# A change to a kernel

A Trainium2 kernel in raw Bass. Each change is traced through the code before it is run; then its result is given, and at the end why.

## The inputs

The reference program's inputs, by name, type and shape:

~~~text
x: float32 [4, 512, 256]
ctx_768: float32 [4, 64, 192]
L0_attn_Wq: float32 [256, 256]
L0_attn_Wk: float32 [256, 256]
L0_attn_Wv: float32 [256, 256]
L0_attn_Wo: float32 [256, 256]
L0_xattn_Wq: float32 [256, 1024]
L0_xattn_Wk: float32 [192, 1024]
L0_xattn_Wv: float32 [192, 1024]
L0_xattn_Wo: float32 [1024, 256]
L0_xattn_bo: float32 [256]
L0_ffn_router_w: float32 [8, 256]
L0_ffn_router_b: float32 [8]
L0_ffn_experts_inter: float32 [7, 256, 1024]
L0_ffn_experts_out: float32 [7, 1024, 256]
L1_attn_Wq: float32 [256, 256]
L1_attn_bq: float32 [256]
L1_attn_Wk: float32 [256, 256]
L1_attn_bk: float32 [256]
L1_attn_Wv: float32 [256, 256]
L1_attn_bv: float32 [256]
L1_attn_Wo: float32 [256, 256]
L1_attn_bo: float32 [256]
L1_xattn_Wq: float32 [256, 256]
L1_xattn_bq: float32 [256]
L1_xattn_Wkv: float32 [512, 192]
L1_xattn_bkv: float32 [512]
L1_xattn_Wo: float32 [256, 256]
L1_xattn_bo: float32 [256]
L1_ffn_wg: float32 [256, 8]
L1_ffn_w1: float32 [8, 256, 1024]
L1_ffn_b1: float32 [8, 1024]
L1_ffn_w2: float32 [8, 1024, 256]
L1_ffn_b2: float32 [8, 256]
L2_attn_W_in: float32 [1024, 256]
L2_attn_conv_w: float32 [512, 1, 4]
L2_attn_conv_b: float32 [512]
L2_attn_W_x: float32 [33, 512]
L2_attn_W_dt: float32 [512, 1]
L2_attn_b_dt: float32 [512]
L2_attn_A_log: float32 [16]
L2_attn_D_param: float32 [512]
L2_attn_W_out: float32 [256, 512]
L2_attn_ln_g: float32 [512]
L2_attn_ln_b: float32 [512]
L2_xattn_g_x: float32 [256]
L2_xattn_b_x: float32 [256]
L2_xattn_g_c: float32 [192]
L2_xattn_b_c: float32 [192]
L2_xattn_Wq: float32 [256, 1024]
L2_xattn_Wk: float32 [192, 1024]
L2_xattn_Wv: float32 [192, 1024]
L2_xattn_Wo: float32 [1024, 256]
L2_ffn_w_gate: float32 [768, 256]
L2_ffn_w_up: float32 [768, 256]
L2_ffn_w_down: float32 [256, 768]
L3_attn_A: float32 [64, 64]
L3_attn_B: float32 [64, 256]
L3_attn_C: float32 [256, 64]
L3_attn_gamma: float32 [256]
L3_attn_beta: float32 [256]
L3_xattn_Wq: float32 [256, 256]
L3_xattn_bq: float32 [256]
L3_xattn_Wk: float32 [192, 256]
L3_xattn_bk: float32 [256]
L3_xattn_Wv: float32 [192, 256]
L3_xattn_bv: float32 [256]
L3_xattn_Wo: float32 [256, 256]
L3_xattn_bo: float32 [256]
L3_ffn_w_gate: float32 [256, 8]
L3_ffn_w_expert: float32 [256, 256]
L3_ffn_b_expert: float32 [256]
~~~

## The kernel

This version passes the check below. Parts that the changes do not touch are left out, as marked.

~~~python
from contextlib import ExitStack
import concourse.bass as bass
from concourse import mybir
F32 = mybir.dt.float32
BF16 = mybir.dt.bfloat16
I32 = mybir.dt.int32
U32 = mybir.dt.uint32
ACT = mybir.ActivationFunctionType
ALU = mybir.AluOpType
AX = mybir.AxisListType.X
P = 128
BATCH, SEQ, DM = 4, 512, 256
TOK = BATCH * SEQ
TILES = TOK // P
QT = SEQ // P
KC = DM // P
HEADS = 16
BANK = 512
# ... lines 19 to 36 left out
    def sb(self, name, shape, dt=F32):
        return self.stack.enter_context(self.nc.sbuf_tensor(f"{self.prefix}_{name}", list(shape), dt))
    def ps(self, name, shape, dt=F32):
        return self.stack.enter_context(self.nc.psum_tensor(f"{self.prefix}_{name}", list(shape), dt))
    def sem(self, name):
        self.sems.append(self.nc.alloc_semaphore(f"{self.prefix}_{name}"))
        return self.sems[-1]
    def block(self):
        return self.nc.Block()
class Chain:
    def __init__(self, eng, sem, base=0):
        self.eng, self.sem, self.base, self.n = eng, sem, base, 0
    def step(self, ins):
        self.n += 1
        ins.then_inc(self.sem, 1)
        self.eng.wait_ge(self.sem, self.base + self.n)
def setup_constants(nc, S, c):
    c["ident"] = S.sb("ident", [P, P])
# ... lines 55 to 58 left out
        def _(pool):
            nc.gpsimd.memset(c["ident"][:], 0.0).then_inc(made, 1)
            nc.gpsimd.memset(c["ones"][:], 1.0).then_inc(made, 1)
            pool.wait_ge(made, 2)
            nc.gpsimd.affine_select(out=c["ident"][:], in_=c["ident"][:], compare_op=ALU.not_equal, fill=1.0,
                                    base=0, pattern=[[-1, P]], channel_multiplier=1).then_inc(made, 1)
            pool.wait_ge(made, 3)
def row_stats_to_affine(nc, ch, st, mean, rstd, tmp, half):
    ch.step(nc.vector.tensor_tensor(mean, st[:, :, 1], st[:, :, 4], ALU.add))
    ch.step(nc.vector.tensor_scalar(mean, mean, 0.5, None, ALU.mult))
    ch.step(nc.vector.tensor_tensor(tmp, st[:, :, 1], mean, ALU.subtract))
    ch.step(nc.vector.tensor_tensor(tmp, tmp, tmp, ALU.mult))
    ch.step(nc.vector.tensor_tensor(rstd, st[:, :, 2], st[:, :, 5], ALU.add))
    ch.step(nc.vector.tensor_scalar(rstd, rstd, 1.0 / (2 * half), LN_EPS, ALU.mult, ALU.add))
    ch.step(nc.vector.tensor_tensor(rstd, rstd, tmp, ALU.add))
# ... lines 74 to 76 left out
    def _(sp):
        for dst, src in loads[0::2]:
            sp.dma_start(dst, src).then_inc(loaded[0], 16)
        if loads:
            sp.wait_ge(loaded[0], 16 * len(loads[0::2]))
# ... lines 82 to 120 left out
            def _(pe):
                turn_blocks(nc, pe, groups, pt, c["ident"], loads, loaded, tr_ready, copied)
            @block.scalar
            def _(act):
                from_act(act)
                copy_blocks(act, nc.scalar.copy, groups, pt, tr_ready, copied[0], 0, 2)
                if loads[1::2]:
                    act.wait_ge(loaded[1], 16 * len(loads[1::2]))
            @block.vector
            def _(dve):
                copy_blocks(dve, nc.vector.tensor_copy, groups, pt, tr_ready, copied[1], 1, 2)
def normalise(nc, c, name, affine, loads, groups):
    x, xn, xnT, ident = c["x"], c["xn"], c["xnT"], c["ident"]
    rounds = 1 if affine is None else 2
    with Scope(nc, name) as S:
        st = S.sb("stats", [P, TILES, 6])
        mean, rstd, tmp = (S.sb(n, [P, TILES]) for n in ("mean", "rstd", "tmp"))
# ... lines 138 to 141 left out
        var_ready, std_ready, step = S.sem("var_ready"), S.sem("std_ready"), S.sem("step")
# ... lines 143 to 200 left out
HD = DM // HEADS
# ... lines 202 to 219 left out
def self_attention(nc, name, c, wts, given, window):
    x, xn, xnT = c["x"], c["xn"], c["xnT"]
# ... lines 222 to 230 left out
    WU = NU // QT
# ... lines 232 to 234 left out
    AT_NM, AT_TURN, AT_BACK, AT_Y, AT_LOAD = (1, 4, 6, 7, (3, 5)) if window else (3, 7, 11, 14, (8, 12))
    with Scope(nc, name) as S:
# ... lines 237 to 262 left out
        part = [S.sb(n, [P, 2 * KC, SEQ], BF16) for n in ("hi", "mid", "lo")]
# ... lines 264 to 278 left out
        A, B = Bank(S, "bank_a"), Bank(S, "bank_b")
# ... lines 280 to 295 left out
        with S.block() as block:
            @block.tensor
            def _(pe):
                def project(b, j):
                    bank, at = (A, 0) if j < KC else (B, 1)
                    qk_at[b, j] = bank, at, bank.take(pe)
                    for kc in range(KC):
                        ins = nc.tensor.matmul(m_ps[:, at, :], wqk[:, kc, j // KC, j % KC * P:(j % KC + 1) * P],
                                               xnT[:, kc, b * SEQ:(b + 1) * SEQ], start=kc == 0, stop=kc == KC - 1)
                    ins.then_inc(bank.ready, 1)
# ... lines 306 to 352 left out
                def weigh(n):
# ... lines 354 to 362 left out
                    q0, cols = (kt * P, prob_units[kt * WU][2]) if window else (0, SEQ)
# ... lines 364 to 373 left out
                        ins = nc.tensor.transpose(m_ps[:, 1, q * P:(q + 1) * P], o_raw[:, s % 2, q * P:(q + 1) * P], c["ident"][:])
# ... lines 375 to 380 left out
                            ins = nc.tensor.transpose(m_ps[:, at, q * P:(q + 1) * P], o_n[:, b % 2, q, k * P:(k + 1) * P], c["ident"][:])
# ... lines 382 to 410 left out
                for s in range(NG):
                    b, g = s // GROUPS, s % GROUPS
                    for i in range(NU):
# ... lines 414 to 427 left out
                        if i in AT_LOAD and b < 2:
                            half = AT_LOAD.index(i)
# ... lines 430 to 493 left out
                V.tensor_copy(identb[:], c["ident"][:]).then_inc(cleared, 1)
# ... lines 495 to 529 left out
            def _(act):
                E = nc.scalar
                def evacuate(b, j):
# ... lines 533 to 540 left out
                    scale = HD ** -0.5 if j < KC else 1.0
                    bias = bqk[:, j:j + 1] if given else 0.0
# ... lines 543 to 557 left out
                def copy_out(s):
                    act.wait_ge(pv_done, (s + 1) * QT)
                    if s >= 2:
                        act.wait_ge(B.ready, turn_at[s - 2])
                    E.copy(o_raw[:, s % 2, :], o_ps[:]).then_inc(o_copied, 1)
# ... lines 563 to 586 left out
            def _(pool):
                G = nc.gpsimd
# ... lines 589 to 687 left out
CT = CTOK // P
CK = ((0, P), (P, CD - P))
HK = HEADS * CTX
def cross_attention(nc, name, c, wts, dh, out_in=False, norm_ctx=False, clamp=None):
    x, xnT, ident, ones = c["x"], c["xnT"], c["ident"], c["ones"]
# ... lines 693 to 697 left out
    with Scope(nc, name) as S:
# ... lines 699 to 704 left out
        flag = S.sb("flag", [P, 1], I32) if guarded else None
        with Scope(nc, name + "p") as W:
# ... lines 707 to 727 left out
            with Scope(nc, name + "r") as R:
# ... lines 729 to 774 left out
                if norm_ctx:
                    st, mean, rstd, tmp = R.sb("st", [P, CT, 6]), R.sb("mean", [P, CT]), R.sb("rstd", [P, CT]), R.sb("tmp", [P, CT])
                    step, var_ready, std_ready = R.sem("step"), R.sem("var_ready"), R.sem("std_ready")
# ... lines 778 to 793 left out
                        def _(act):
                            act.wait_ge(var_ready, 1)
                            nc.scalar.activation(tmp[:], tmp[:], ACT.Sqrt).then_inc(std_ready, 1)
            if norm_ctx:
                prepare(nc, name + "c", c, [], turn_ctx)
            with Scope(nc, name + "k") as R:
                kv_ps = R.ps("kv_ps", [P, 4, BANK])
                kv_ready, kv_free = R.sem("kv_ready"), R.sem("kv_free")
                with R.block() as block:
# ... lines 803 to 812 left out
                    def _(dve):
                        for j in range(2 * NC):
                            n, cc = j // NC, j % NC
                            dve.wait_ge(kv_ready, j + 1)
                            scale = dh ** -0.5 if n == 0 else 1.0
# ... lines 818 to 844 left out
                    def _(pool):
                        for b in range(BATCH):
                            if b >= 2:
                                pool.wait_ge(vo_ready, b - 1)
                            diagonal(nc.gpsimd, b, 1).then_inc(v_diag_ready, 1)
# ... lines 850 to 908 left out
                            ch.step(v.tensor_reduce(sums[:, 2 * BATCH:], c["xn"][:].rearrange("p t n -> p (t n)"), AX, ALU.add))
# ... lines 910 to 930 left out
        t_ps = S.ps("t_ps", [P, HK])
# ... lines 932 to 954 left out
        def run(eng, program, if_nan=False):
# ... lines 956 to 961 left out
        with S.block() as block:
# ... lines 963 to 978 left out
            def _(pe):
                def program():
                    pe.sem_inc(pT_ready, 2)
                    def scores(b, q, t):
                        pe.wait_ge(x_staged, t + 1)
                        pe.wait_ge(shifted_ready, t + 1)
                        for half in range(2):
                            cols = bass.ts(half, BANK)
# ... lines 987 to 1088 left out
NE = 8
BIG = 1 << 20
def route(nc, S, name, c, gate_w, gate_b, transposed, choices, capacity, dropped_expert=None):
    xnT, ident, ones = c["xnT"], c["ident"], c["ones"]
    T3 = [P, TILES, NE]
    res = {n: [S.sb(f"{n}{j}", [P, TILES]) for j in range(choices)] for n in ("weight", "keep", "slot")}
    with Scope(nc, name) as R:
# ... lines 1096 to 1103 left out
        bias = None
        if gate_b is not None:
            bias = R.sb("bias", [P, NE])
# ... lines 1107 to 1116 left out
        before = R.sb("before", [P, P])
        lg_ready, shifted_ready, exp_ready, mask_ready, counts_ready, step, made = (R.sem(n) for n in (
            "lg_ready", "shifted_ready", "exp_ready", "mask_ready", "counts_ready", "step", "made"))
# ... lines 1120 to 1125 left out
            def _(pool):
                nc.gpsimd.iota(number[:], pattern=[[1, NE]], base=0, channel_multiplier=0,
                               allow_small_or_imprecise_dtypes=True).then_inc(made, 1)
                nc.gpsimd.memset(before[:], 1.0).then_inc(made, 1)
                pool.wait_ge(made, 2)
                nc.gpsimd.affine_select(out=before[:], in_=before[:], compare_op=ALU.is_ge, fill=0.0, base=-1,
                                        pattern=[[1, P]], channel_multiplier=-1).then_inc(made, 1)
# ... lines 1133 to 1145 left out
            def _(act):
                act.wait_ge(shifted_ready, 1)
                nc.scalar.activation(probs[:], logits[:], ACT.Exp).then_inc(exp_ready, 1)
# ... lines 1149 to 1219 left out
def gated_linear(nc, name, c, wts, capacity):
    x, xnT = c["x"], c["xnT"]
    with Scope(nc, name) as S:
# ... lines 1223 to 1227 left out
        scale, biased = S.sb("scale", [P, TILES]), S.sb("biased", [P, 2, DM])
        y_ready, y_read, step = S.sem("y_ready"), S.sem("y_read"), S.sem("step")
        with S.block() as block:
            @block.tensor
            def _(pe):
                for t in range(TILES):
                    if t >= 4:
                        pe.wait_ge(y_read, t - 3)
                    for k in range(KC):
                        ins = nc.tensor.matmul(y_ps[:, t % 4, 0:DM], xnT[:, k, t * P:(t + 1) * P], w[:, k, :], start=k == 0, stop=k == KC - 1)
                    ins.then_inc(y_ready, 1)
# ... lines 1239 to 1250 left out
def mixture(nc, name, c, wts, n_exp, choices, disp, eout, filled):
    x, xn, ident, ones = c["x"], c["xn"], c["ident"], c["ones"]
# ... lines 1253 to 1260 left out
    with Scope(nc, name) as S:
# ... lines 1262 to 1270 left out
        b1_sb = None if l0 else S.sb("b1", [P, NE, HC])
# ... lines 1272 to 1290 left out
        t_ps = S.ps("t_ps", [P, KC, cap])
# ... lines 1292 to 1305 left out
        with S.block() as block:
# ... lines 1307 to 1431 left out
            def _(act):
                def body(e, u, turn):
                    for m in range(0, HC, 2):
                        act.wait_ge(h_ready, e * HC + (m + 1))
                        bias = 0.0 if l0 else b1_sb[:, bass.ds(e, 1), m]
# ... lines 1437 to 1442 left out
def quantised_ffn(nc, name, c, wts):
    x, xn, xnT, ident, ones = c["x"], c["xn"], c["xnT"], c["ident"], c["ones"]
    FF = 768
    FC = FF // P
    QB = 32
    with Scope(nc, name) as S:
# ... lines 1449 to 1459 left out
            step = R.sem("step")
# ... lines 1461 to 1482 left out
        up, gate = S.sb("up", [P, FC, TOK]), S.sb("gate", [P, FC, TOK])
        scratch = xn[:].rearrange("p t n -> p (t n)").rearrange("p (u n) -> p u n", u=2)
        QN = 5
# ... lines 1486 to 1488 left out
        scale = S.sb("scale", [P, QN, 2])
# ... lines 1490 to 1493 left out
         y_ready, y_added) = (S.sem(n) for n in ("step", "peak_ready", "row_ps_ready", "row_ready", "all_ready", "x_quantised", "ff_ready",
                                                 "ff_copied", "rounded", "sig_ready", "o_ready", "y_ready", "y_added"))
# ... lines 1496 to 1613 left out
def state_space(nc, name, c, wts):
    x, xn, xnT, ident = c["x"], c["xn"], c["xnT"], c["ident"]
    NS = 64
    ROUNDS = 9
    with Scope(nc, name) as S:
# ... lines 1619 to 1626 left out
                def _(dve):
                    nc.vector.memset(bT[:], 0.0)
                    nc.vector.memset(pw[:], 0.0)
# ... lines 1630 to 1641 left out
        with S.block() as block:
# ... lines 1643 to 1670 left out
            def _(dve):
                dve.wait_ge(u_ready, 1)
                nc.vector.tensor_copy(X[:], u_ps[:]).then_inc(added, 1)
                for r in range(ROUNDS):
                    s = 1 << r
                    dve.wait_ge(u_ready, r + 2)
                    nc.vector.tensor_tensor(X[:, :, s:], X[:, :, s:], u_ps[:, :, 0:SEQ - s], ALU.add).then_inc(added, 1)
            @block.scalar
            def _(act):
                for r in range(ROUNDS - 1):
                    act.wait_ge(p_ready, r + 1)
                    nc.scalar.copy(pw[:, (r + 1) % 2], p_ps[:, :, 0:P]).then_inc(p_copied, 1)
                for t in range(TILES):
                    act.wait_ge(y_ready, t + 1)
                    nc.scalar.activation(xn[:, t, :], y_ps[:, t % 4, 0:DM], ACT.Gelu).then_inc(y_free, 1)
        st, mean, rstd, tmp = S.sb("st", [P, TILES, 6]), S.sb("mean", [P, TILES]), S.sb("rstd", [P, TILES]), S.sb("tmp", [P, TILES])
# ... lines 1687 to 1689 left out
        step, var_ready, std_ready = S.sem("step"), S.sem("var_ready"), S.sem("std_ready")
        with S.block() as block:
            @block.vector
            def _(dve):
# ... lines 1694 to 1698 left out
                v.tensor_copy(tmp[:], rstd[:]).then_inc(var_ready, 1)
                dve.wait_ge(std_ready, 1)
# ... lines 1701 to 1713 left out
            def _(act):
                act.wait_ge(var_ready, 1)
                nc.scalar.activation(tmp[:], tmp[:], ACT.Sqrt).then_inc(std_ready, 1)
def selective_scan(nc, name, c, wts):
    x, xn, xnT, ident, ones = c["x"], c["xn"], c["xnT"], c["ident"], c["ones"]
    DI, NST, TAPS = 512, 16, 4
    C4 = DI // P
    NX = 2 * NST + 1
    with Scope(nc, name) as S:
        winT = S.sb("winT", [P, KC, 2 * DI])
        wxT = S.sb("wxT", [P, C4, NX])
        woutT = S.sb("woutT", [P, C4, DM])
        cols = S.sb("cols", [P, 6, C4])
        conv_w = S.sb("conv_w", [P, C4, TAPS])
        A = S.sb("A", [P, NST])
        sel = S.sb("sel", [P, 2 * NST, P], BF16)
        hmax = S.sb("hmax", [P, BATCH * NST * 2 + 1])
        flag_f, flag = S.sb("flag_f", [P, 2]), S.sb("flag", [P, 1], I32)
        with Scope(nc, name + "w") as R:
            raw_in, raw_out, raw_x = R.sb("raw_in", [P, 8, DM]), R.sb("raw_out", [P, KC, DI]), R.sb("raw_x", [NX, DI])
            made, a_ready = R.sem("made"), R.sem("a_ready")
            loads = [(raw_in[:], wts["W_in"].rearrange("(t p) d -> p t d", p=P)), (raw_out[:], wts["W_out"].rearrange("(t p) d -> p t d", p=P)),
                     (raw_x[0:NX - 1], wts["W_x"][1:NX]), (raw_x[NX - 1:NX], wts["W_x"][0:1]),
                     (cols[:, 5, :], wts["W_dt"].rearrange("(c p) o -> p (c o)", p=P)),
                     (conv_w[:], wts["conv_w"].rearrange("(c p) o k -> p c (o k)", p=P)),
                     (A[:], wts["A_log"][None, :].to_broadcast([P, NST]))]
            for j, n in enumerate(("conv_b", "b_dt", "D_param", "ln_g", "ln_b")):
                loads.append((cols[:, j, :], wts[n].rearrange("(c p) -> p c", p=P)))
            jobs = [(winT[:, k, t * P:(t + 1) * P], raw_in[:, t, k * P:(k + 1) * P]) for t in range(8) for k in range(KC)]
            jobs += [(wxT[:, k, :], raw_x[:, k * P:(k + 1) * P]) for k in range(C4)]
            jobs += [(woutT[:, k, t * P:(t + 1) * P], raw_out[:, t, k * P:(k + 1) * P]) for t in range(KC) for k in range(C4)]
            with nc.allow_non_contiguous_dma(reason="per-channel vectors"):
                prepare(nc, name + "t", c, loads, jobs)
            with R.block() as block:
                @block.gpsimd
                def _(pool):
                    ch = Chain(pool, made)
                    ch.step(nc.gpsimd.memset(sel[:], 0.0))
                    for n in range(3):
                        ch.step(nc.gpsimd.affine_select(out=sel[:], in_=sel[:], compare_op=ALU.not_equal, fill=1.0, base=-2 * NST * n,
                                                        pattern=[[-1, 2 * NST], [0, P]], channel_multiplier=1))
                @block.vector
                def _(dve):
                    nc.vector.memset(hmax[:], 0.0)
                    nc.vector.tensor_scalar(A[:], A[:], 5.0, None, ALU.min).then_inc(a_ready, 1)
                    dve.wait_ge(a_ready, 2)
                    nc.vector.tensor_scalar(A[:], A[:], -1.0, None, ALU.mult)
                @block.scalar
                def _(act):
# ... lines 1763 to 1770 stand in the diff
        one_pass = dict(nc=nc, c=c, T=T, ps=(big, b_ps, c_ps), w=(winT, wxT, woutT, cols, conv_w, A, sel), hmax=hmax,
                        gate_dram=gate_dram, dims=(DI, NST, TAPS, C4, NX))
        with S.block() as block:
            @block.vector
            def _(dve):
                nc.vector.memset(T["xd3"][:], 0.0)
        with Scope(nc, name + "f") as F:
            scan_pass(F, name + "f", flag=None, **one_pass)
        with Scope(nc, name + "g") as F:
            step, summed, bad = F.sem("step"), F.sem("summed"), F.sem("bad")
            with F.block() as block:
                @block.vector
                def _(dve):
                    ch, v = Chain(dve, step), nc.vector
                    ch.step(v.tensor_reduce(flag_f[:, 0:1], A[:], AX, ALU.max, apply_absolute_value=True))
                    ch.step(v.tensor_scalar(flag_f[:, 0:1], flag_f[:, 0:1], 1.99, 1e35, ALU.is_gt, ALU.mult))
                    ch.step(v.tensor_copy(hmax[:, BATCH * NST * 2:], flag_f[:, 0:1]))
                    ch.step(v.tensor_reduce(flag_f[:, 0:1], hmax[:], AX, ALU.max))
                    v.tensor_scalar(flag_f[:, 1:2], flag_f[:, 0:1], EXP_70, None, ALU.is_gt).then_inc(bad, 1)
                    dve.wait_ge(summed, 1)
                    ch.step(v.tensor_scalar(flag[:], b_ps[:, 0, 0:1], 0.5, None, ALU.is_gt))
                @block.tensor
                def _(pe):
                    pe.wait_ge(bad, 1)
                    nc.tensor.matmul(b_ps[:, 0, 0:1], ones[:], flag_f[:, 1:2], start=True, stop=True).then_inc(summed, 1)
        with Scope(nc, name + "s") as F:
            scan_pass(F, name + "s", flag=flag, **one_pass)
        with S.block() as block:
            @block.vector
            def _(dve):
                nc.vector.tensor_tensor(x[:], x[:], xn[:], ALU.add)
def scan_pass(F, name, nc, c, T, ps, w, hmax, gate_dram, dims, flag):
    def run(eng, program):
        if flag is None:
            program()
# ... lines 1806 to 1812 stand in the diff
    xnT = c["xnT"]
    winT, wxT, woutT, cols, conv_w, A, sel = w
    big, b_ps, c_ps = ps
    DI, NST, TAPS, C4, NX = dims
    u, dt, xd, xd3 = T["u"], T["dt"], T["rs"][0:NX], T["xd3"]
    xc = T["h"][:].rearrange("p a c t -> p (a c t)")[:, 0:C4 * (SEQ + TAPS - 1)].rearrange("p (c t) -> p c t", c=C4)
    conv, gate, pre, softplus = T["w"][:, 0], T["w"][:, 1], T["dA"][:, 0], T["dA"][:, 1]
    CONV_B, B_DT, W_DT = 0, 1, 5
    NR = 2 * NST
    (xc_ready, z_ready, xc_read, z_done, z_stored, conv_ready, u_ready, xd_ready, xd_copied, split_done, dt_ps_ready, pre_ready, sp_ready,
     conv_step, split_step, dt_step, act_step, taken) = (G.sem(n) for n in (
         "xc_ready", "z_ready", "xc_read", "z_done", "z_stored", "conv_ready", "u_ready", "xd_ready", "xd_copied", "split_done",
         "dt_ps_ready", "pre_ready", "sp_ready", "conv_step", "split_step", "dt_step", "act_step", "taken"))
    def batches(eng, first, both, last):
        first(0)
        both(0)
        with eng.Fori(1, BATCH - 1) as b:
            both(b)
        last(BATCH - 1)
    with G.block() as block:
        @block.tensor
        def _(pe):
            def project(b, half):
                for m in range(half * C4, (half + 1) * C4):
                    if half:
                        pe.wait_ge(xc_read, b * C4 + (m - C4 + 1))
                    elif not (isinstance(b, int) and b == 0):
                        pe.wait_ge(z_done, b * C4 + (m - C4 + 1))
                    for k in range(KC):
                        ins = nc.tensor.matmul(big[:, m % C4, :], winT[:, k, m * P:(m + 1) * P], xnT[:, k, bass.ds(b * SEQ, SEQ)],
                                               start=k == 0, stop=k == KC - 1)
                    ins.then_inc(z_ready if half else xc_ready, 1)
# ... lines 1845 to 1849 left out
            def steps(b):
                pe.wait_ge(xd_copied, b + 1)
                pe.wait_ge(pre_ready, b + 1)
                nc.tensor.matmul(b_ps[:, 0, :], c["ones"][NX - 1:NX, :], xd[NX - 1:NX, :], start=True, stop=True).then_inc(dt_ps_ready, 1)
# ... lines 1854 to 1871 left out
        def _(dve):
            V = nc.vector
            def convolve(b, m):
                ch = Chain(dve, conv_step, b * (C4 * (TAPS - 1)) + m * (TAPS - 1))
                dve.wait_ge(xc_ready, b * C4 + (m + 1))
                V.tensor_copy(xc[:, m, TAPS - 1:], big[:, m, :]).then_inc(xc_read, 1)
# ... lines 1878 to 1899 left out
            def bias(b):
# ... lines 1901 to 1934 left out
        def _(act):
            E = nc.scalar
# ... lines 1937 to 1965 left out
        def _(sp):
            def program():
                with sp.Fori(0, BATCH) as b:
                    sp.wait_ge(z_done, b * C4 + C4)
                    sp.dma_start(gate_dram[bass.ds(b, 1)].rearrange("b p c t -> p (b c) t"), gate).then_inc(z_stored, 16)
                sp.wait_ge(z_stored, 16 * BATCH + 16)
            run(sp, program)
def scan_states(G, nc, c, T, ps, w, hmax, gate_dram, dims, exact, run):
    ident = c["ident"]
    winT, wxT, woutT, cols, conv_w, A, sel = w
    big, b_ps, c_ps = ps
    DI, NST, TAPS, C4, NX = dims
    u_all, dt_all, dtu, xd3, dA, wd, rs = (T[n] for n in ("u", "dt", "dtu", "xd3", "dA", "w", "rs"))
    h_all, c_sb = T["h"], c["xn"][:, 0:2 * SEQ // DM, :].rearrange("p a b -> p (a b)").rearrange("p (n t) -> p n t", t=SEQ)
    WIDE = [P, C4, SEQ]
    (brow_ready, crow_ready, w_ready, clipped, dA_ready, scan_done, h_ready, c_copied, hC_ready, acc_done, y_copied, dtu_ready, exact_step,
     aexp, taken) = (G.sem(n) for n in (
# ... lines 1983 to 1986 left out
    with G.block() as block:
        @block.tensor
        def _(pe):
            def program():
                pe.sem_inc(acc_done, 2)
                with pe.Fori(0, BATCH) as b:
                    xd_b = xd3[:, bass.ds(b, 1), :].rearrange("p b t -> p (b t)")
                    def b_row(n):
                        pe.wait_ge(w_ready, b * NST + (n + 1))
                        nc.tensor.matmul(b_ps[:, n % 2, :], sel[:, n, :], xd_b, start=True, stop=True).then_inc(brow_ready, 1)
                    def c_row(n):
                        pe.wait_ge(c_copied, b * NST + (n + 1))
                        nc.tensor.matmul(c_ps[:, n % 2, :], sel[:, NST + n, :], xd_b, start=True, stop=True).then_inc(crow_ready, 1)
# ... lines 2000 to 2003 left out
                    pe.wait_ge(y_copied, b + 1)
                    for n in range(NST):
# ... lines 2006 to 2009 left out
                        pe.wait_ge(hC_ready, b * NST + (n + 3))
                        for k in range(C4):
                            ins = nc.tensor.matmul(big[:, k, :], ident[:], dA[:, n % 3, k, :], start=n == 0, stop=n == NST - 1)
                        ins.then_inc(acc_done, 1)
            run(pe, program)
        @block.vector
        def _(dve):
            V = nc.vector
            def program():
                dve.sem_inc(w_ready, 2)
                with dve.Fori(0, BATCH) as b:
                    V.tensor_tensor(dtu[:], at(dt_all, b), at(u_all, b), ALU.mult).then_inc(dtu_ready, 1)
                    dve.wait_ge(dtu_ready, b + 1)
                    def drive(n):
                        dve.wait_ge(brow_ready, b * NST + (n + 1))
                        V.tensor_tensor(wd[:, n % 2], dtu[:], b_ps[:, n % 2, None, :].to_broadcast(WIDE), ALU.mult).then_inc(w_ready, 1)
                        dve.wait_ge(w_ready, b * NST + (n + 3))
                        V.tensor_scalar(wd[:, n % 2], wd[:, n % 2], 10.0, -10.0, ALU.min, ALU.max).then_inc(clipped, 1)
                    def scan(n):
                        dAn, wn, h = dA[:, n % 3], wd[:, n % 2], h_all[:, n % 2]
                        dve.wait_ge(clipped, b * NST + (n + 1))
                        dve.wait_ge(dA_ready, b * NST + (n + 1))
                        dve.wait_ge(hC_ready, b * NST + (n + 1))
# ... lines 2033 to 2036 left out
                        with dve.Fori(1, SEQ) as t:
                            st = Chain(dve, exact_step, (b * NST + n) * (3 * (SEQ - 1)) + (t - 1) * 3)
# ... lines 2039 to 2042 left out
                        V.tensor_copy(rs[:, 0:1], rs[:, 0:1]).then_inc(h_ready, 1)
# ... lines 2044 to 2050 left out
        def _(pool):
            def program():
                pool.sem_inc(hC_ready, 2)
                with pool.Fori(0, BATCH) as b:
                    for n in range(NST):
                        pool.wait_ge(c_copied, b * NST + (n + 3))
                        pool.wait_ge(h_ready, b * NST + (n + 1))
                        nc.gpsimd.tensor_tensor(dA[:, n % 3], h_all[:, n % 2], c_sb[:, n % 2, None, :].to_broadcast(WIDE),
                                                ALU.mult).then_inc(hC_ready, 1)
            run(pool, program)
        @block.scalar
        def _(act):
            E = nc.scalar
            def program():
                act.sem_inc(y_copied, 1)
                act.sem_inc(c_copied, 2)
                with act.Fori(0, BATCH) as b:
                    for n in range(NST):
                        act.wait_ge(acc_done, b * NST + (max(n - 2, 0) + 2))
                        act.sem_inc(taken, 1)
                        E.activation(dA[:, n % 3], at(dt_all, b), ACT.Exp, scale=A[:, n:n + 1]).then_inc(aexp, 1)
                        act.wait_ge(aexp, b * NST + (n + 1))
                        E.mul(dA[:, n % 3, :, 0], dA[:, n % 3, :, 0], 0.0).then_inc(dA_ready, 1)
                        act.wait_ge(crow_ready, b * NST + (n + 1))
                        act.wait_ge(hC_ready, b * NST + (n + 1))
                        E.copy(c_sb[:, n % 2, :], c_ps[:, n % 2, :]).then_inc(c_copied, 1)
                    act.wait_ge(dtu_ready, b + 1)
                    act.wait_ge(acc_done, b * NST + (NST + 2))
                    act.sem_inc(taken, 1)
                    E.copy(at(dt_all, b), big[:]).then_inc(y_copied, 1)
            run(act, program)
# ... lines 2082 to 2096 stand in the diff
            def b_row(i):
# ... lines 2098 to 2122 stand in the diff
            def drive(i):
                b = i // NST
                if i % NST == 0:
                    if b:
                        dve.wait_ge(w_ready, i)
# ... lines 2128 to 2186 stand in the diff
    big, b_ps, c_ps = ps
    DI, NST, TAPS, C4, NX = dims
    u_all, y_all, rs, sq, gate = T["u"], T["dt"], T["rs"], T["dA"][:, 0], T["w"]
    y_done = T["dA"][:, 1]
    D_PAR, LN_G, LN_B = 2, 3, 4
    WIDE = [P, C4, SEQ]
    (mean_ready, centred, sq_ready, var_ready, v_ready, std_ready, yf_ready, delta_ready, delta_copied, gate_in,
     dstep, taken) = (G.sem(n) for n in (
         "mean_ready", "centred", "sq_ready", "var_ready", "v_ready", "std_ready", "yf_ready", "delta_ready", "delta_copied",
         "gate_in", "dstep", "taken"))
    def at(a, b):
        return a[:, bass.ds(b, 1)].rearrange("p b c t -> p (b c) t")
    def batches(eng, first, both, last):
        first(0)
        with eng.Fori(0, BATCH - 2) as b:
            both(b)
        both(BATCH - 2)
        last(BATCH - 1)
    with G.block() as block:
        @block.tensor
        def _(pe):
            def mean(b):
                pe.wait_ge(centred, b + 1)
                for k in range(C4):
                    ins = nc.tensor.matmul(b_ps[:, 0, :], ones[:], y_all[:, bass.ds(b, 1), k, :].rearrange("p b t -> p (b t)"),
                                           start=k == 0, stop=k == C4 - 1)
                ins.then_inc(mean_ready, 1)
            def variance(b):
# ... lines 2215 to 2218 left out
                ins.then_inc(var_ready, 1)
            def project(b):
                pe.wait_ge(yf_ready, b + 1)
                for q in range(QT):
                    pe.wait_ge(delta_copied, b * QT + (q + 1))
                    for k in range(C4):
                        ins = nc.tensor.matmul(big[:, q, 0:DM], y_done[:, k, q * P:(q + 1) * P], woutT[:, k, :], start=k == 0, stop=k == C4 - 1)
                    ins.then_inc(delta_ready, 1)
# ... lines 2227 to 2240 left out
        def _(dve):
# ... lines 2242 to 2249 left out
            def finish(b):
                ch = Chain(dve, dstep, b * STEPS)
                dve.wait_ge(std_ready, b + 1)
                ch.step(V.reciprocal(rs[:], rs[:]))
                dve.wait_ge(delta_ready, b * QT + 1)
# ... lines 2255 to 2262 left out
                dve.wait_ge(gate_in, b * 16 + 16)
                V.tensor_tensor(y, y, gate[:, 0], ALU.mult).then_inc(yf_ready, 1)
            def variance(b):
                dve.wait_ge(var_ready, b + 1)
                V.tensor_scalar(rs[:], b_ps[:, 1, :], 1.0 / DI, LN_EPS, ALU.mult, ALU.add).then_inc(v_ready, 1)
# ... lines 2268 to 2274 left out
            def program():
                dve.sem_inc(v_ready, 1)
                dve.sem_inc(delta_ready, 1)
# ... lines 2278 to 2280 left out
        def _(act):
            E = nc.scalar
            def square(b):
                act.wait_ge(centred, b + 2)
                if not (isinstance(b, int) and b == 0):
                    act.wait_ge(var_ready, b)
                act.sem_inc(taken, 1)
                E.activation(sq, at(y_all, b), ACT.Square).then_inc(sq_ready, 1)
            def root(b):
                act.wait_ge(v_ready, b + 2)
                E.activation(rs[:], rs[:], ACT.Sqrt).then_inc(std_ready, 1)
            def copy_out(b):
                for q in range(QT):
                    act.wait_ge(delta_ready, b * QT + (q + 2))
                    E.copy(xn[:, b * QT + q, :], big[:, q, 0:DM]).then_inc(delta_copied, 1)
# ... lines 2296 to 2307 left out
        def _(sp):
            def program():
                sp.dma_start(gate[:, 0], gate_dram[0]).then_inc(gate_in, 16)
                with sp.Fori(1, BATCH) as b:
                    sp.wait_ge(yf_ready, b)
                    sp.dma_start(gate[:, 0], gate_dram[bass.ds(b, 1)].rearrange("b p c t -> p (b c) t")).then_inc(gate_in, 16)
            run(sp, program)
# ... lines 2315 to 2326 left out
        def _(dve):
            nc.vector.memset(zeros[:], 0.0).then_inc(zeroed, 1)
        @block.scalar
        def _(act):
            act.wait_ge(zeroed, 1)
            for n in range(2):
                disp, _, filled = c[f"moe{n}"]
                act.dma_start(disp.rearrange("(t p) d -> p t d", p=P),
                              zeros[:, None, :].to_broadcast([P, disp.shape[0] // P, DM])).then_inc(filled, 16)
# ... lines 2336 to 2343 left out
        c["xn"] = S.sb("xn", [P, TILES, DM])
# ... lines 2345 to 2353 left out
            def _(sp):
                for q in range(4):
                    sp.dma_start(c["x"][:, 4 * q:4 * q + 4, :], x_dram[:, 4 * q:4 * q + 4, :]).then_inc(x_loaded, 16)
                sp.wait_ge(x_loaded, 64)
# ... lines 2358 to 2396 left out
            def _(sp):
                for q in range(4):
                    sp.dma_start(out_dram[:, 4 * q:4 * q + 4, :], c["x"][:, 4 * q:4 * q + 4, :]).then_inc(x_stored, 16)
                sp.wait_ge(x_stored, 64)
                for n in range(2):
                    sp.wait_ge(c[f"moe{n}"][2], 16)
# ... lines 2403 to 2419 left out
~~~

## The check

Each version is built for the chip and then run in the instruction-level simulator with its race detector on. The run must end, and the outputs must be finite and agree with the reference within bounds. A version can fail by a data race, a semaphore race, a deadlock, NaN or inf, wrong values, a read of memory that it has not written, or a refusal by the build. The simulator fills memory that was never written with NaN and refuses most reads of bytes that still belong to an earlier tile.

## Change 1, to the kernel above

~~~diff
--- before.py
+++ after.py
@@ -1763,8 +1763,9 @@
                     act.wait_ge(a_ready, 1)
                     nc.scalar.activation(A[:], A[:], ACT.Exp).then_inc(a_ready, 1)
         T = {n: S.sb(n, shape) for n, shape in dict(
-            u=[P, BATCH, C4, SEQ], dt=[P, BATCH, C4, SEQ], dtu=[P, C4, SEQ], dA=[P, 3, C4, SEQ], w=[P, 2, C4, SEQ],
+            u=[P, BATCH, C4, SEQ], dt=[P, BATCH, C4, SEQ], dtu=[P, C4, SEQ], aw=[P, 5, C4, SEQ],
             h=[P, 2, C4, SEQ], rs=[P, SEQ]).items()}
+        T["dA"], T["w"] = T["aw"][:, 0:3], T["aw"][:, 3:5]
         T["xd3"] = S.sb("xd3", [P, BATCH, SEQ], BF16)
         gate_dram = nc.dram_tensor(f"{name}_gate", [BATCH, P, C4, SEQ], F32, kind="Internal").ap()
         big, b_ps, c_ps = S.ps("big", [P, 4, BANK]), S.ps("b_ps", [P, 2, BANK]), S.ps("c_ps", [P, 2, BANK])
@@ -1806,7 +1807,7 @@
             return
         with eng.If(eng.value_load(flag[0:1, 0:1], min_val=0, max_val=1) != 0):
             program()
-    for part, block in (("i", scan_inputs), ("r", scan_states if flag is not None else scan_fast), ("o", scan_outputs)):
+    for part, block in (("i", scan_inputs), ("r", scan_states if flag is not None else scan_fast), ("o", scan_outputs if flag is not None else scan_close)):
         with Scope(nc, name + part) as G:
             block(G, nc, c, T, ps, w, hmax, gate_dram, dims, flag is not None, run)
 def scan_inputs(G, nc, c, T, ps, w, hmax, gate_dram, dims, exact, run):
@@ -2082,15 +2083,21 @@
 def scan_fast(G, nc, c, T, ps, w, hmax, gate_dram, dims, exact, run):
     ident, xn = c["ident"], c["xn"]
     winT, wxT, woutT, cols, conv_w, A, sel = w
-    big, b_ps, c_ps = ps
+    acc, b_ps, t_ps = ps
     DI, NST, TAPS, C4, NX = dims
-    u_all, dt_all, dtu, xd3, dA, wd, h_all = (T[n] for n in ("u", "dt", "dtu", "xd3", "dA", "w", "h"))
-    c_sb = xn[:, 0:4, :].rearrange("p a b -> p (a b)").rearrange("p (n t) -> p n t", t=SEQ)
-    seen = xn[:, 4:8, :].rearrange("p a b -> p (a b)").rearrange("p (j c t) -> p j c t", j=2, c=C4)
+    u_all, dt_all, dtu, xd3, h_all = (T[n] for n in ("u", "dt", "dtu", "xd3", "h"))
+    dA, wd = T["aw"][:, 0:2], T["aw"][:, 2:5]
+    seen = xn[:, 0:4, :].rearrange("p a b -> p (a b)").rearrange("p (j c t) -> p j c t", j=2, c=C4)
+    hCT = xn[:, 8:16, :].rearrange("p a b -> p (a b)").rearrange("p (n t) -> p n t", t=DI)
     WIDE = [P, C4, SEQ]
     N = BATCH * NST
-    brow_ready, crow_ready, w_ready, clipped, dA_made, dA_ready, h_ready, c_copied, hC_ready, acc_done, y_copied, dtu_ready, checked = (G.sem(n) for n in (
-        "brow_ready", "crow_ready", "w_ready", "clipped", "dA_made", "dA_ready", "h_ready", "c_copied", "hC_ready", "acc_done", "y_copied", "dtu_ready", "checked"))
+    ct = G.sb("ct", [P, 2, QT, NST])
+    brow_ready, w_ready, clipped, dA_made, dA_ready, h_ready, t_ready, ct_ready, hC_ready, acc_done, y_copied, dtu_ready, checked = (G.sem(n) for n in (
+        "brow_ready", "w_ready", "clipped", "dA_made", "dA_ready", "h_ready", "t_ready", "ct_ready", "hC_ready", "acc_done", "y_copied", "dtu_ready", "checked"))
+    def turn_use(i, tb):
+        return QT * i + tb + i // NST + 1
+    def columns_use(b):
+        return QT * NST * b + b
     with G.block() as block:
         @block.tensor
         def _(pe):
@@ -2098,25 +2105,52 @@
                 if i >= 2:
                     pe.wait_ge(w_ready, i - 1)
                 nc.tensor.matmul(b_ps[:, i % 2, :], sel[:, i % NST, :], xd3[:, i // NST, :], start=True, stop=True).then_inc(brow_ready, 1)
-            def c_row(i):
-                if i >= 2:
-                    pe.wait_ge(c_copied, i - 1)
-                nc.tensor.matmul(c_ps[:, i % 2, :], sel[:, NST + i % NST, :], xd3[:, i // NST, :], start=True, stop=True).then_inc(crow_ready, 1)
+            def columns(b):
+                r = columns_use(b)
+                if b:
+                    pe.wait_ge(hC_ready, QT * NST * b - 1)
+                for tb in range(QT):
+                    for k in range(C4):
+                        ins = nc.tensor.matmul(t_ps[:, r % 2, tb * NST:(tb + 1) * NST], u_all[:, b, k, tb * P:(tb + 1) * P], wxT[:, k, NST:2 * NST],
+                                               start=k == 0, stop=k == C4 - 1)
+                ins.then_inc(t_ready, 1)
+            def turn(i, tb):
+                b, r = i // NST, turn_use(i, tb)
+                if i % NST == 0 and tb < 2:
+                    if tb == 1:
+                        pe.wait_ge(ct_ready, b + 1)
+                    elif b:
+                        pe.wait_ge(hC_ready, QT * i)
+                else:
+                    pe.wait_ge(hC_ready, QT * i + tb - 1)
+                pe.wait_ge(h_ready, i + 1)
+                for k in range(C4):
+                    ins = nc.tensor.transpose(t_ps[:, r % 2, k * P:(k + 1) * P], h_all[:, i % 2, k, tb * P:(tb + 1) * P], ident[:])
+                ins.then_inc(t_ready, 1)
+            def gather(i, tb):
+                n = i % NST
+                if n == 0 and i and tb == 0:
+                    pe.wait_ge(y_copied, i // NST)
+                pe.wait_ge(hC_ready, QT * i + tb + 1)
+                nc.tensor.matmul(acc[:, tb, :], ident[:], hCT[:, tb, :], start=n == 0, stop=n == NST - 1).then_inc(acc_done, 1)
             for i in range(2):
                 b_row(i)
-                c_row(i)
-            b_row(2)
             for i in range(N):
-                if i + 3 < N:
-                    b_row(i + 3)
                 if i + 2 < N:
-                    c_row(i + 2)
-                if i % NST == 0 and i:
-                    pe.wait_ge(y_copied, i // NST)
-                pe.wait_ge(hC_ready, i + 1)
-                for k in range(C4):
-                    ins = nc.tensor.matmul(big[:, k, :], ident[:], dA[:, i % 3, k, :], start=i % NST == 0, stop=i % NST == NST - 1)
-                ins.then_inc(acc_done, 1)
+                    b_row(i + 2)
+                if i % NST == 0:
+                    columns(i // NST)
+                turn(i, 0)
+                turn(i, 1)
+                if i:
+                    gather(i - 1, 2)
+                    gather(i - 1, 3)
+                turn(i, 2)
+                gather(i, 0)
+                turn(i, 3)
+                gather(i, 1)
+            gather(N - 1, 2)
+            gather(N - 1, 3)
         @block.vector
         def _(dve):
             V = nc.vector
@@ -2128,59 +2162,174 @@
                     V.tensor_tensor(dtu[:], dt_all[:, b], u_all[:, b], ALU.mult).then_inc(dtu_ready, 1)
                     dve.wait_ge(dtu_ready, b + 1)
                 dve.wait_ge(brow_ready, i + 1)
-                if i >= 2:
-                    dve.wait_ge(h_ready, i - 1)
-                V.tensor_tensor(wd[:, i % 2], dtu[:], b_ps[:, i % 2, None, :].to_broadcast(WIDE), ALU.mult).then_inc(w_ready, 1)
+                if i >= 3:
+                    dve.wait_ge(h_ready, i - 2)
+                V.tensor_tensor(wd[:, i % 3], dtu[:], b_ps[:, i % 2, None, :].to_broadcast(WIDE), ALU.mult).then_inc(w_ready, 1)
+            def clip(i):
                 dve.wait_ge(w_ready, i + 1)
-                V.tensor_scalar(wd[:, i % 2], wd[:, i % 2], 10.0, -10.0, ALU.min, ALU.max).then_inc(clipped, 1)
+                V.tensor_scalar(wd[:, i % 3], wd[:, i % 3], 10.0, -10.0, ALU.min, ALU.max).then_inc(clipped, 1)
             def scan(i):
                 dve.wait_ge(clipped, i + 1)
                 dve.wait_ge(dA_ready, i + 1)
                 if i >= 2:
-                    dve.wait_ge(hC_ready, i - 1)
+                    dve.wait_ge(t_ready, turn_use(i - 2, QT - 1) + 1)
                     dve.wait_ge(checked, i - 1)
-                V.tensor_tensor_scan(out=h_all[:, i % 2].rearrange("p c t -> p (c t)"), data0=dA[:, i % 3].rearrange("p c t -> p (c t)"),
-                                     data1=wd[:, i % 2].rearrange("p c t -> p (c t)"), initial=0.0, op0=ALU.mult, op1=ALU.add).then_inc(h_ready, 1)
+                V.tensor_tensor_scan(out=h_all[:, i % 2].rearrange("p c t -> p (c t)"), data0=dA[:, i % 2].rearrange("p c t -> p (c t)"),
+                                     data1=wd[:, i % 3].rearrange("p c t -> p (c t)"), initial=0.0, op0=ALU.mult, op1=ALU.add).then_inc(h_ready, 1)
             drive(0)
+            drive(1)
+            clip(0)
             for i in range(N):
+                if i + 2 < N:
+                    drive(i + 2)
                 if i + 1 < N:
-                    drive(i + 1)
+                    clip(i + 1)
                 scan(i)
         @block.gpsimd
         def _(pool):
-            G_ = nc.gpsimd
             for i in range(N):
-                pool.wait_ge(c_copied, i + 1)
-                pool.wait_ge(h_ready, i + 1)
-                G_.tensor_tensor(dA[:, i % 3], h_all[:, i % 2], c_sb[:, i % 2, None, :].to_broadcast(WIDE), ALU.mult).then_inc(hC_ready, 1)
+                pool.wait_ge(dA_made, i + 1)
+                nc.gpsimd.memset(dA[:, i % 2, :, 0:1], 0.0).then_inc(dA_ready, 1)
         @block.scalar
         def _(act):
             E = nc.scalar
+            def decay(i):
+                b, n = i // NST, i % NST
+                if i >= 2:
+                    act.wait_ge(h_ready, i - 1)
+                E.activation(dA[:, i % 2], dt_all[:, b], ACT.Exp, scale=A[:, n:n + 1]).then_inc(dA_made, 1)
+            def weigh(i, tb):
+                b, n, r = i // NST, i % NST, turn_use(i, tb)
+                act.wait_ge(t_ready, r + 1)
+                if i:
+                    act.wait_ge(acc_done, QT * (i - 1) + tb + 1)
+                E.activation(hCT[:, tb, :], t_ps[:, r % 2, :], ACT.Copy, scale=ct[:, b % 2, tb, n:n + 1]).then_inc(hC_ready, 1)
             def check(i):
-                act.wait_ge(h_ready, i + 1)
                 if i:
                     act.wait_ge(checked, i)
                 E.activation(seen[:, 0], h_all[:, i % 2, :, 0:SEQ:4], ACT.Exp, accum_out=hmax[:, 2 * i:2 * i + 1])
                 E.activation(seen[:, 1], h_all[:, i % 2, :, 0:SEQ:4], ACT.Exp, scale=-1.0, accum_out=hmax[:, 2 * i + 1:2 * i + 2]).then_inc(checked, 1)
+            def copy_out(b):
+                act.wait_ge(acc_done, QT * NST * (b + 1))
+                act.wait_ge(dtu_ready, b + 1)
+                E.copy(dt_all[:, b], acc[:]).then_inc(y_copied, 1)
+            decay(0)
+            decay(1)
             for i in range(N):
-                b, n = i // NST, i % NST
-                if i >= 3:
-                    act.wait_ge(acc_done, i - 2)
-                if n == 2 and b:
-                    E.copy(dt_all[:, b - 1], big[:]).then_inc(y_copied, 1)
-                E.activation(dA[:, i % 3], dt_all[:, b], ACT.Exp, scale=A[:, n:n + 1]).then_inc(dA_made, 1)
-                act.wait_ge(dA_made, i + 1)
-                E.mul(dA[:, i % 3, :, 0], dA[:, i % 3, :, 0], 0.0).then_inc(dA_ready, 1)
-                act.wait_ge(crow_ready, i + 1)
-                if i >= 2:
-                    act.wait_ge(hC_ready, i - 1)
-                E.copy(c_sb[:, i % 2, :], c_ps[:, i % 2, :]).then_inc(c_copied, 1)
-                if i >= 2:
-                    check(i - 2)
-            check(N - 2)
-            check(N - 1)
-            act.wait_ge(acc_done, N)
-            E.copy(dt_all[:, BATCH - 1], big[:]).then_inc(y_copied, 1)
+                b = i // NST
+                if i % NST == 0:
+                    act.wait_ge(t_ready, columns_use(b) + 1)
+                    E.copy(ct[:, b % 2].rearrange("p q n -> p (q n)"), t_ps[:, columns_use(b) % 2, 0:QT * NST]).then_inc(ct_ready, 1)
+                    act.wait_ge(ct_ready, b + 1)
+                weigh(i, 0)
+                weigh(i, 1)
+                if i % NST == 0 and b:
+                    copy_out(b - 1)
+                if i + 2 < N:
+                    decay(i + 2)
+                weigh(i, 2)
+                weigh(i, 3)
+                check(i)
+            copy_out(BATCH - 1)
+def scan_close(G, nc, c, T, ps, w, hmax, gate_dram, dims, exact, run):
+    xn, ident = c["xn"], c["ident"]
+    winT, wxT, woutT, cols, conv_w, A, sel = w
+    yT, d_ps, _ = ps
+    DI, NST, TAPS, C4, NX = dims
+    u_all, y_all = T["u"], T["dt"]
+    done, gate = T["aw"][:, 0:2], T["aw"][:, 2:4]
+    D_PAR, LN_G, LN_B = 2, 3, 4
+    st = G.sb("st", [P, TILES, 6])
+    mean, rstd, tmp = (G.sb(n, [P, TILES]) for n in ("mean", "rstd", "tmp"))
+    step, var_ready, std_ready, stats_ready, skip_ready, normed, yT_ready, mixed, gated, delta_ready, delta_copied, gate_even = (G.sem(n) for n in (
+        "step", "var_ready", "std_ready", "stats_ready", "skip_ready", "normed", "yT_ready", "mixed", "gated", "delta_ready", "delta_copied", "gate_even"))
+    gate_odd = G.sem("gate_odd")
+    PARTS = ((0, 1), (1, BATCH))
+    with G.block() as block:
+        @block.tensor
+        def _(pe):
+            def turn(b):
+                for k in range(C4):
+                    if b:
+                        pe.wait_ge(mixed, (b - 1) * C4 + k + 1)
+                    for q in range(QT):
+                        pe.wait_ge(normed, b * QT + q + 1)
+                        ins = nc.tensor.transpose(yT[:, k, q * P:(q + 1) * P], y_all[:, b, q, k * P:(k + 1) * P], ident[:])
+                    ins.then_inc(yT_ready, 1)
+            def project(b):
+                pe.wait_ge(gated, b + 1)
+                for q in range(QT):
+                    if b and q % 2 == 0:
+                        pe.wait_ge(delta_copied, (b - 1) * 2 + q // 2 + 1)
+                    for k in range(C4):
+                        ins = nc.tensor.matmul(d_ps[:, q // 2, q % 2 * DM:(q % 2 + 1) * DM], done[:, b % 2, k, q * P:(q + 1) * P], woutT[:, k, :],
+                                               start=k == 0, stop=k == C4 - 1)
+                    if q % 2:
+                        ins.then_inc(delta_ready, 1)
+            turn(0)
+            for b in range(BATCH):
+                if b + 1 < BATCH:
+                    turn(b + 1)
+                project(b)
+        @block.vector
+        def _(dve):
+            V = nc.vector
+            ch = Chain(dve, step)
+            for p, (b0, b1) in enumerate(PARTS):
+                lo, hi = b0 * QT, b1 * QT
+                for i in range(lo, hi):
+                    ins = V.bn_stats(st[:, i, :], y_all[:, i // QT, i % QT, :])
+                ch.step(ins)
+                row_stats_to_affine(nc, ch, st[:, lo:hi], mean[:, lo:hi], rstd[:, lo:hi], tmp[:, lo:hi], DI // 2)
+                V.tensor_copy(tmp[:, lo:hi], rstd[:, lo:hi]).then_inc(var_ready, 1)
+                dve.wait_ge(std_ready, p + 1)
+                ch.step(V.reciprocal(rstd[:, lo:hi], tmp[:, lo:hi]))
+                V.scalar_tensor_tensor(out=mean[:, lo:hi], in0=mean[:, lo:hi], scalar=-1.0, in1=rstd[:, lo:hi], op0=ALU.mult, op1=ALU.mult).then_inc(stats_ready, 1)
+            for b in range(BATCH):
+                dve.wait_ge(skip_ready, b + 1)
+                if b >= 2:
+                    dve.wait_ge(delta_ready, (b - 1) * 2)
+                for k in range(C4):
+                    dve.wait_ge(yT_ready, b * C4 + k + 1)
+                    V.scalar_tensor_tensor(out=done[:, b % 2, k], in0=yT[:, k, :], scalar=cols[:, LN_G, k:k + 1], in1=u_all[:, b, k],
+                                           op0=ALU.mult, op1=ALU.add).then_inc(mixed, 1)
+                dve.wait_ge(mixed, (b + 1) * C4)
+                dve.wait_ge((gate_even, gate_odd)[b % 2], 16 * (b // 2) + 16)
+                V.tensor_tensor(done[:, b % 2], done[:, b % 2], gate[:, b % 2], ALU.mult).then_inc(gated, 1)
+        @block.scalar
+        def _(act):
+            E = nc.scalar
+            def skip(b):
+                for k in range(C4):
+                    ins = E.activation(u_all[:, b, k], u_all[:, b, k], ACT.Identity, scale=cols[:, D_PAR, k:k + 1], bias=cols[:, LN_B, k:k + 1])
+                ins.then_inc(skip_ready, 1)
+            def norm(b):
+                for q in range(QT):
+                    i = b * QT + q
+                    E.activation(y_all[:, b, q], y_all[:, b, q], ACT.Identity, scale=rstd[:, i:i + 1], bias=mean[:, i:i + 1]).then_inc(normed, 1)
+            def copy_out(b):
+                for half in range(2):
+                    act.wait_ge(delta_ready, 2 * b + half + 1)
+                    t = b * QT + 2 * half
+                    E.copy(xn[:, t:t + 2, :], d_ps[:, half, :].rearrange("p (t n) -> p t n", n=DM)).then_inc(delta_copied, 1)
+            skip(0)
+            for p, (b0, b1) in enumerate(PARTS):
+                act.wait_ge(var_ready, p + 1)
+                E.activation(tmp[:, b0 * QT:b1 * QT], tmp[:, b0 * QT:b1 * QT], ACT.Sqrt).then_inc(std_ready, 1)
+                act.wait_ge(stats_ready, p + 1)
+                norm(b0)
+                skip(b0 + 1)
+            norm(2)
+            skip(3)
+            norm(3)
+            for b in range(BATCH):
+                copy_out(b)
+        @block.sync
+        def _(sp):
+            for b in range(BATCH):
+                if b >= 2:
+                    sp.wait_ge(gated, b - 1)
+                sp.dma_start(gate[:, b % 2], gate_dram[b]).then_inc((gate_even, gate_odd)[b % 2], 16)
 def scan_outputs(G, nc, c, T, ps, w, hmax, gate_dram, dims, exact, run):
     xn, ones = c["xn"], c["ones"]
     winT, wxT, woutT, cols, conv_w, A, sel = w
~~~

### Trace

1. Hunks in order.
 - Allocation: `dA` and `w` become views of one tile `aw=[P, 5, C4, SEQ]`.
 - `scan_pass`: the unflagged pass ends in `scan_close` instead of `scan_outputs`.
 - `scan_fast` head: `c_ps` is renamed `t_ps`; `dA` has 2 slots and `wd` has 3; `seen`, `hCT` sit in `xn`; a new tile `ct`; new semaphores `t_ready`, `ct_ready`; `turn_use`, `columns_use`.
 - PE: `c_row` goes; `columns`, `turn`, `gather` come.
 - DVE: `drive` is split from `clip`, with new guards on `scan`.
 - Pool: only a memset of column 0.
 - ACT: `decay`, `weigh`, `check`, `copy_out`.
 - `scan_close`: a new block with a gate DMA.

2. Space. `5*4*512*4 = 40960` bytes equals the old 3+2 slots. Visible residents are x, xn, xnT (49152, taking xnT as [P, 2, 2048]), ident and ones (1024, taking ones as [P, P]), weights and small tiles including `sel` 8192 and `hmax` (21760), u and dt (65536), dtu 8192, aw 40960, h 16384, rs 2048, xd3 4096. They total 209152 of about 212,800 bytes, leaving about 3,600. `ct` takes 2·4·16·4 = 512, and `scan_close` takes 384 + 3·64 = 576 in a different scope. Both fit what is visible; hidden constants would have to exceed about 3 KiB. PSUM stays at 4+2+2 banks.

3. Do the views in `xn` collide? `seen` is tiles 0–3 (1024 floats = 2·4·128); `hCT` is tiles 8–15 (2048 = 4·512). They are disjoint, and the old `c_sb` has no reader left in `scan_fast`. `scan_states` and `scan_outputs` index `dA` and `w` the same way through the views.

4. `t_ps` bank rotation. `columns_use(0)=0`, `turn_use(0,0)=1`, `turn_use(15,3)=64`, `columns_use(1)=65`, `turn_use(16,0)=66`: consecutive, and each use increments `t_ready` once, so `t_ready >= r+1` is exact.
 - Ordinary use: `turn(i,2)` reuses the bank of `turn(i,0)`, whose reader makes `hC_ready` 4i+1, and the wait is `QT*i + tb - 1` = 4i+1.
 - Boundary: use 65 takes bank 1 after use 63, `turn(15,2)`; its reader brings 63 and the wait is `QT*NST*b - 1` = 63. Use 66 follows use 64 and waits 64. Use 67 follows the columns and waits `ct_ready` 2.
 - First trip: use 1 is on an untouched bank; use 2 waits `ct_ready` 1.
 Every bank is released by its own reader before PE returns, so ACT and PE never share a bank.

5. Does `columns` build the right C? `raw_x` rows 0–31 hold W_x[1:33], so `wxT[:, k, NST:2*NST]` is C. The product is [time, 16] at columns `tb*16`. The Skill page on PSUM says a later start in one bank clears bits, not data, and each tb group closes before the next, so earlier columns keep their sums. `ct[:, b%2, tb, n]` is then per-partition time, matching the transposed `h`.

6. Could PE and ACT wait on each other? Trip i=1: `turn(1,0)` waits hC 3 and `turn(1,1)` waits 4; `weigh(0,2)` and `weigh(0,3)` have no acc wait and follow `turn(0,2)`, `turn(0,3)`. `gather(0,2)`, `gather(0,3)` follow. `weigh(1,0)` needs `acc_done` 1, issued in PE trip 0; `weigh(1,2)` needs 3, issued before `turn(1,2)`. Gathers run in (i,tb) order, so counts are 4i+tb+1.
 Trip 16: `copy_out(0)` waits `acc_done` 64, from `gather(15,3)` after `turn(16,1)`; ACT has passed `weigh(16,1)`. `gather(16,0)` waits `y_copied` 1 and lies after `turn(16,2)`, which needs only hC 65. No cycle. Last trip: the trailing gathers feed `copy_out(3)` at 256.

7. DVE against PE. `drive(i+2)` needs `b_row(i+2)`, at the top of PE trip i; PE trip i−1 ends at `gather(i-1,1)`, needing only `scan(i-1)`, already issued. `b_row(i+2)` waits `w_ready` i+1, met by `drive(i)`. Slot reuse of `wd`: `drive(3)` waits `h_ready` 1, the end of `scan(0)`. `drive(16)` still waits `w_ready` 16 before rewriting `dtu`. This holds.

8. `dA` and `h` hazards. `decay(i)` waits `h_ready` i−1, the end of `scan(i-2)`, sole reader of that slot. Pool's memset waits `dA_made`, and `scan` waits `dA_ready`, incremented by Pool alone. `scan(i)` overwrites `h` after `t_ready` of `turn(i-2,3)` and `checked` i−1, covering PE and ACT readers. `check` lost its own `h_ready` wait: is its read ordered? ACT has passed `t_ready` for `turn(i,3)`, and PE waited `h_ready` i+1 before that transpose, so it is ordered through PE.

9. `copy_out` writes `dt_all[:, b]` while `dtu` might read it: `dtu_ready` b+1 closes that. ACT's own last decay of the batch is finished because `h_ready` of its scan was reached through the gathers. The result is y as [time, q, DI], which is how `scan_close` reads it.

10. Operand legality in the new code. `ACT.Copy` takes a [P,1] scale and no bias tensor; the Skill's ScalarE page lets scale be a pointer operand, though it notes special operand handling for Copy. `ACT.Identity` takes pointer scale and bias. DVE's `scalar_tensor_tensor` has one PSUM input only. Pool touches SBUF only.

11. `scan_close` statistics. `bn_stats` runs on 512 values; `half = 256` gives M2/512 and the mean-difference term. Parts cover tiles 0–3 and 4–15, distinct columns of `st`, `mean`, `rstd`, `tmp`. ACT meets `var_ready` 1, `stats_ready` 1, then 2, 2, and `norm` runs in order 0,1,2,3, so `normed` is b·4+q+1; `norm(0)` touches a batch whose statistics are complete. `skip` counts 1..4 in order.

12. `scan_close` loops. `turn(1)` waits `mixed` k+1 per bank, produced by DVE batch 0 from `turn(0)`. `project(0)` waits `gated` 1; DVE batch 2 waits `delta_ready` 2 from `project(0)`, before `turn(2)` in PE order, so no cycle. `project(1)` waits `delta_copied` 1 and 2, given by ACT after its norms, which need no PE. Two start groups per `d_ps` bank are sequential, and ACT reads after both.

13. Gate DMA. Batches 0 and 2 use `gate_even`, 1 and 3 `gate_odd`; batch 2 waits `gated` 1, so increments on one semaphore never overlap and waits of 16 and 32 are exact. The exact pass rebuilds u from xnT, so the in-place `skip` does no harm.

14. Is D·u added after the norm in the reference? The lines of `finish` that decide are left out. The printed old `mean` reads `y_all`, and only gating is shown later. No contradiction is seen, so some value risk remains.

15. No fault was found. The riskiest new access is the shared two-bank `t_ps` at the batch boundary, closed by `pe.wait_ge(hC_ready, QT * NST * b - 1)` with `ct_ready`. Residual risks are the Copy with pointer scale, hidden space, and the formula of step 14. The forecast is a pass.

Verdict before the run: it passes the check (chance of passing: 84 in 100).

### Result

The version passed the check. It also gave the right result on a Trainium2 chip.

## Why change 1 passed

A near version failed with a semaphore race:

~~~text
SemaphoreRace: DVE (I-17617) waits for semaphore $162 l2sfo_gate_in >= 16, which can be met by SP (I-17714) (incremented it to 16) and also by SP (I-17715) (incremented it to 32): on hardware the wait may pass after either.
~~~

From that version to this one:

~~~diff
--- before.py
+++ after.py
@@ -2242,6 +2242,7 @@
     st = G.sb("st", [P, TILES, 6])
     mean, rstd, tmp = (G.sb(n, [P, TILES]) for n in ("mean", "rstd", "tmp"))
-    step, var_ready, std_ready, stats_ready, skip_ready, normed, yT_ready, mixed, gated, delta_ready, delta_copied, gate_in = (G.sem(n) for n in (
-        "step", "var_ready", "std_ready", "stats_ready", "skip_ready", "normed", "yT_ready", "mixed", "gated", "delta_ready", "delta_copied", "gate_in"))
+    step, var_ready, std_ready, stats_ready, skip_ready, normed, yT_ready, mixed, gated, delta_ready, delta_copied, gate_even = (G.sem(n) for n in (
+        "step", "var_ready", "std_ready", "stats_ready", "skip_ready", "normed", "yT_ready", "mixed", "gated", "delta_ready", "delta_copied", "gate_even"))
+    gate_odd = G.sem("gate_odd")
     PARTS = ((0, 1), (1, BATCH))
     with G.block() as block:
@@ -2294,5 +2295,5 @@
                                            op0=ALU.mult, op1=ALU.add).then_inc(mixed, 1)
                 dve.wait_ge(mixed, (b + 1) * C4)
-                dve.wait_ge(gate_in, 16 * b + 16)
+                dve.wait_ge((gate_even, gate_odd)[b % 2], 16 * (b // 2) + 16)
                 V.tensor_tensor(done[:, b % 2], done[:, b % 2], gate[:, b % 2], ALU.mult).then_inc(gated, 1)
         @block.scalar
@@ -2329,5 +2330,5 @@
                 if b >= 2:
                     sp.wait_ge(gated, b - 1)
-                sp.dma_start(gate[:, b % 2], gate_dram[b]).then_inc(gate_in, 16)
+                sp.dma_start(gate[:, b % 2], gate_dram[b]).then_inc((gate_even, gate_odd)[b % 2], 16)
 def scan_outputs(G, nc, c, T, ps, w, hmax, gate_dram, dims, exact, run):
     xn, ones = c["xn"], c["ones"]
~~~

The weakest place is the gate prefetch in `scan_close`. SP issues the loads for batches 0 and 1 with nothing between them, since `if b >= 2:` guards only the later two.

In the near version both loads added 16 to `gate_in`. The message shows DVE's wait for 16 being met by I-17714, which brought it to 16, and by I-17715, which brought it to 32. The DMA skill page states the rule: when two DMAs in flight share one semaphore, engine completions of the second can fill the count before the first has fully landed.

`then_inc((gate_even, gate_odd)[b % 2], 16)` separates them. Batches 0 and 2 share `gate_even`, but batch 2 is issued only after `gated` 1, which follows DVE's wait for 16 on it. Batch 3 waits for `gated` 2 in the same way after batch 1. Each semaphore then has one load in flight, and the waits 16, 16, 32, 32 are exact. The same `gated` wait also protects reuse of the two gate slots.

The old `scan_outputs` used one `gate_in` safely because `sp.wait_ge(yf_ready, b)` stood before each later load. The near version on a chip: not run.

The trace in hindsight. The forecast was right. Step 13 decided it: it puts batches 0 and 2 on `gate_even`, 1 and 3 on `gate_odd`, and finds "increments on one semaphore never overlap". Step 15 ranked the `t_ps` boundary as riskier; steps 4 and 6 close that one.

Step 7 is false in "needing only `scan(i-1)`": `gather(i-1,1)` waits for `hC_ready` 4(i−1)+2, which ACT raises in `weigh(i-1,1)`. That wait is still met.

Step 13's "rebuilds u from xnT" and step 14's order of norm and `D_param` rested on left-out lines. The result settles the step 14 doubt, the hidden space in step 2 and the Copy scale in step 10.

To carry over. When a change lets two DMAs be in flight where a wait used to separate them, check that each in-flight buffer has its own completion semaphore, unless every wait counts all the loads in flight on it, and that the next load on that semaphore is issued only after a step that followed the wait on the previous one, or after the previous load has completed.
